# A change to a kernel

A Trainium2 kernel in raw Bass. Each change is traced through the code before it is run; then its result is given, and at the end why.

## The inputs

From the reference program:

~~~python
kernel_name = 'mk_hybrid_d2_jaxref_r4_1bf1d2'
~~~

The reference program's inputs, by name, type and shape:

~~~text
L0_attn_a_x: float32 [8, 512, 256]
L0_attn_a_Wq: float32 [256, 256]
L0_attn_a_Wk: float32 [256, 256]
L0_attn_a_Wv: float32 [256, 256]
L0_attn_a_Wproj: float32 [256, 256]
L0_attn_a_lq1: float32 [16]
L0_attn_a_lk1: float32 [16]
L0_attn_a_lq2: float32 [16]
L0_attn_a_lk2: float32 [16]
L0_attn_b_gamma_h: float32 [256]
L0_attn_b_wq_h: float32 [256, 512]
L0_attn_b_wkv_h: float32 [256, 1024]
L0_attn_b_wo_h: float32 [512, 256]
L0_attn_b_ln_g: float32 [256]
L0_attn_b_ln_b: float32 [256]
L0_attn_b_wqkv_l: float32 [256, 1536]
L0_attn_b_wo_l: float32 [512, 256]
L0_attn_b_rt_q: float32 [256]
L0_attn_b_rt_kv: float32 [256]
L0_ffn_router_w: float32 [256, 8]
L0_ffn_router_b: float32 [8]
L0_ffn_sw1: float32 [256, 512]
L0_ffn_sb1: float32 [512]
L0_ffn_sw2: float32 [512, 256]
L0_ffn_sb2: float32 [256]
L0_ffn_rw1: float32 [8, 256, 512]
L0_ffn_rb1: float32 [8, 512]
L0_ffn_rw2: float32 [8, 512, 256]
L0_ffn_rb2: float32 [8, 256]
L1_attn_a_W_in: float32 [1024, 256]
L1_attn_a_conv_w: float32 [512, 1, 4]
L1_attn_a_conv_b: float32 [512]
L1_attn_a_W_x: float32 [32, 512]
L1_attn_a_W_dt: float32 [16, 512]
L1_attn_a_b_dt: float32 [16]
L1_attn_a_A_log: float32 [16]
L1_attn_a_D: float32 [512]
L1_attn_a_W_out: float32 [256, 512]
L1_attn_b_Wq: float32 [256, 256]
L1_attn_b_bq: float32 [256]
L1_attn_b_Wk: float32 [256, 256]
L1_attn_b_bk: float32 [256]
L1_attn_b_Wv: float32 [256, 256]
L1_attn_b_bv: float32 [256]
L1_attn_b_Wo: float32 [256, 256]
L1_attn_b_bo: float32 [256]
L1_ffn_w_gate: float32 [704, 256]
L1_ffn_w_up: float32 [704, 256]
L1_ffn_w_down: float32 [256, 704]
~~~

## The kernel

This version passes the check below. Parts that the changes do not touch are left out, as marked.

~~~python
import math
from contextlib import ExitStack
import numpy as np
import concourse.bass as bass
from concourse import mybir
F32 = mybir.dt.float32
F32R = mybir.dt.float32r
BF16 = mybir.dt.bfloat16
U32 = mybir.dt.uint32
ALU = mybir.AluOpType
ACT = mybir.ActivationFunctionType
AX = mybir.AxisListType
P = 128
B, T, C = 8, 512, 256
# ... lines 15 to 18 left out
def bcast(ap, axis, n):
    a = ap.unsqueeze(axis)
    shape = list(a.shape)
    shape[axis] = n
    return a.to_broadcast(shape)
# ... lines 24 to 67 left out
def normalise(core, dve, b, xn_ready):
    for t in range(NT):
        last = core.nc.vector.tensor_scalar(core.xn[:, t, :], core.res[:, b, t, :], core.mv[:, b, t, 0:1],
                                            core.rstd[:, b, t:t + 1], ALU.subtract, ALU.mult)
# ... lines 72 to 78 left out
DA_H = 8
DA_D = C // DA_H // 2
# ... lines 81 to 89 left out
def diff_attention(core, w, a, spill, beside):
    nc, ps = core.nc, core.ps
    NH = 2 * DA_H
    NS = B * NH
    RING, CHUNKS = 5, 4
    S_BANK, AV_BANK, ODD_BANK, NODD = 0, 3, 5, 3
    place_of = (0, 640, 1024, 512)
    units = ((0, T), (T, 2 * T), (2 * T, 2 * T + 2 * P))
    table = [(-30, "x", 0), (-30, "x", 1), (-27, "qk", 0), (-26, "qk", 1), (-25, "qk", 2), (-24, "qk", 3),
             (-17, "turn", 0), (-16, "turn", 1), (-15, "v", 0), (-14, "turn", 2), (-14, "v", 1), (-13, "turn", 3),
             (29, "heads", 0), (29, "heads", 1), (31, "out", 0), (32, "out", 1)]
    table += [(2 * hv + 5, "back", hv) for hv in range(DA_H)]
    vector_table = [(-33, "normal", 0), (-28, "xlo", 0), (-25, "sum", 0), (-24, "sum", 1), (-23, "sum", 2), (-22, "sum", 3),
                    (-20, "rms", 0), (-20, "rope", 0), (-19, "rope", 1), (-19, "rope", 2), (-18, "rope", 3),
                    (20, "mean", 0), (21, "centre", 0), (22, "square", 0), (23, "var", 0), (27, "scale", 0)]
    scalar_table = [(-21, "rms", 0), (27, "std", 0)]
    pool_table = [(-29, "xhi", 0), (-26, "square", 0), (-25, "square", 1), (-24, "square", 2), (-23, "square", 3),
                  (-20, "swap", 0), (-19, "swap", 1), (-19, "swap", 2), (-18, "swap", 3),
                  (-9, "stack", 0), (-9, "stack", 1), (-1, "stack", 2), (-1, "stack", 3)]
    def spread(jobs):
        slots = {}
        for b in range(B):
            for at, kind, i in jobs:
                slots.setdefault(NH * b + at, []).append((kind, b, i))
# ... lines 114 to 122 left out
    with own, ctx:
        def sb(name, shape, dt=F32):
            return ctx.enter_context(nc.sbuf_tensor("da_" + name, shape, dt))
# ... lines 126 to 132 left out
        qk, sq, rot = sb("qk", [P, NT, 2 * C]), sb("sq", [P, 2 * C]), sb("rot", [P, 2, 2 * C])
        ssum, srcp = sb("ssum", [P, NT, 2 * NH]), sb("srcp", [P, NT, 2 * NH])
# ... lines 135 to 140 left out
        rr, t1, t2 = sb("rr", [P, 2, NT, 2]), sb("t1", [P, NT, 32]), sb("t2", [P, NT, 32])
        att, attsq = sb("att", [P, 2, NT, DA_H, 32]), rot[:, :, :].rearrange("p n (h d) -> p (n h) d", d=32)
# ... lines 143 to 145 left out
        lams, nlam, lprod = sb("lams", [P, 4]), sb("nlam", [P, 1]), sb("lprod", [P, 2, DA_D])
        s_std, s_lam, s_ready, s_w, s_whi = (sem(x) for x in ("std", "lam", "ready", "w", "whi"))
        s_xn, s_raw, s_xhi, s_xlo, s_qkv, s_v, s_sq, s_sum, s_rms, s_qn, s_swap, s_rope, s_thi, s_hl = (
            sem(x) for x in ("xn", "raw", "xhi", "xlo", "qkv", "v", "sq", "sum", "rms", "qn", "swap", "rope", "thi", "hl"))
        s_s, s_e, s_tri, s_av, s_osb, s_att, s_var, s_std2, s_ln, s_outT = (
            sem(x) for x in ("s", "e", "tri", "av", "osb", "att", "var", "std2", "ln", "outT"))
# ... lines 152 to 161 left out
        with nc.Block() as block:
            @block.sync
            def _(sp):
                sp.dma_start(raw_wqk, a["da_wqk"].rearrange("(c p) n -> p c n", p=P)).then_inc(s_w, 16)
                sp.dma_start(raw_wv, a["da_wv"].rearrange("(c p) n -> p c n", p=P)).then_inc(s_w, 16)
                for b in range(B):
                    for i in range(CHUNKS):
# ... lines 169 to 172 left out
                        for par in range(2):
                            for slot, src in enumerate((hi, lo, hi) if i % 2 == 0 else (hi, hi, lo)):
                                rows = spill[i, par, DA_D * slot:DA_D * slot + DA_D]
                                sp.dma_start(rows.rearrange("d (p t) -> (d p) t", t=T),
                                             src[64 * par:64 * par + 64, n % 2, :].bitcast(F32)).then_inc(s_spill[i], 16)
# ... lines 178 to 265 left out
            def _(act):
                def exponentials(n):
                    if n >= RING:
                        act.wait_ge(s_av, (n - RING) // 2 + 1)
                    for u, (c0, c1) in enumerate(units):
                        act.wait_ge(s_s, 3 * n + u + 1)
                        nc.scalar.activation(pt[:, n % RING, c0:c1], ps[:, S_BANK + (3 * n + u) % 3, 0:c1 - c0], ACT.Exp,
                                             scale=1.0 / math.sqrt(DA_D)).then_inc(s_e, 1)
                def heads_out(hv):
# ... lines 275 to 277 left out
                    nc.scalar.copy(osb[:, hv % 2, :], ps[:, AV_BANK + hv % 2, :]).then_inc(s_osb, 1)
                def empty(job):
# ... lines 280 to 284 left out
                    if kind == "x":
# ... lines 286 to 289 left out
                        nc.scalar.copy(raw[:, i, :], bank).then_inc(s_raw, 1)
                        act.drain().then_inc(free, 1)
                    if kind == "qk":
# ... lines 293 to 296 left out
                        nc.scalar.copy(qk[:, i, :], bank).then_inc(s_qkv, 1)
# ... lines 298 to 304 left out
                    if kind == "turn":
# ... lines 306 to 308 left out
                        nc.scalar.copy(hi[:, n % 2, :], bank).then_inc(s_thi, 1)
                    if kind == "heads":
                        act.wait_ge(s_xlo, min(b + 4, B))
                        nc.scalar.copy(outT[:, i, :], bank).then_inc(s_outT, 1)
                        act.drain().then_inc(free, 1)
                def root(kind, b):
                    if kind == "rms":
                        act.wait_ge(s_sum, NT * (b + 1))
                        nc.scalar.activation(ssum[:, :, :], ssum[:, :, :], ACT.Sqrt, bias=core.rms_eps[:, :],
                                             scale=1.0 / DA_D).then_inc(s_rms, 1)
# ... lines 319 to 323 left out
                nc.scalar.copy(wqk[0][:, :, :], raw_wqk).then_inc(s_whi, 1)
                nc.scalar.copy(wv[0][:, :, :], raw_wv).then_inc(s_whi, 1)
# ... lines 326 to 338 left out
            def _(dve):
                def groups(x):
                    return x.rearrange("p (c d r) -> p c d r", d=DA_D, r=4)
                def empty(job):
                    kind, b, i = job
                    bank, free = bank_of(job), free_of(job)
                    if kind == "turn":
                        n = CHUNKS * b + i
                        dve.wait_ge(s_thi, n + 1)
                        nc.vector.tensor_tensor(lo[:, n % 2, :], bank, hi[:, n % 2, :].bitcast(F32),
                                                ALU.subtract).then_inc(s_hl, 1)
                        dve.drain().then_inc(free, 1)
                    if kind == "back":
                        r = i % 2
                        filled(dve, job)
                        sums = bank.rearrange("p (t s d) -> p t s d", t=NT, s=2)
                        nc.vector.reciprocal(rr[:, r, :, :], sums[:, :, :, 32])
                        dve.drain()
                        nc.vector.tensor_scalar(rr[:, r, :, 1:2], rr[:, r, :, 1:2], nlam[:, :], None, ALU.mult)
                        nc.vector.tensor_tensor(t1[:, :, :], sums[:, :, 0, 0:32], bcast(rr[:, r, :, 0], 2, 32), ALU.mult)
                        dve.drain()
                        nc.vector.tensor_tensor(t2[:, :, :], sums[:, :, 1, 0:32], bcast(rr[:, r, :, 1], 2, 32),
                                                ALU.mult).then_inc(free, 1)
                        dve.drain()
                        if i == 0 and b >= 2:
                            filled(dve, ("heads", b - 2, 1))
                        nc.vector.tensor_tensor(att[:, b % 2, :, i, :], t1[:, :, :], t2[:, :, :], ALU.add)
                    if kind == "out":
                        filled(dve, job)
                        nc.vector.tensor_tensor(core.res[:, b, 2 * i:2 * i + 2, :], bank.rearrange("p (t c) -> p t c", t=2),
                                                core.res[:, b, 2 * i:2 * i + 2, :], ALU.add).then_inc(free, 1)
                        if i == 1:
                            dve.drain()
                            token_stats(core, dve, b)
                def normal(b, i):
# ... lines 374 to 376 left out
                def low_x(b, i):
                    dve.wait_ge(s_xhi, b + 1)
                    nc.vector.tensor_tensor(xT[1][:, :, :], raw[:, :, :], xT[0][:, :, :].bitcast(F32),
                                            ALU.subtract).then_inc(s_xlo, 1)
                def sum_squares(b, t):
# ... lines 382 to 384 left out
                    nc.vector.reduce_sum(ssum[:, t, :].rearrange("p (c r) -> p c r", r=4),
                                         groups(sq[:, :]).rearrange("p c d r -> p c r d"),
                                         axis=AX.X).then_inc(s_sum, 1)
                def rms(b, i):
                    dve.wait_ge(s_rms, b + 1)
                    nc.vector.reciprocal(srcp[:, :, :], ssum[:, :, :])
                    dve.drain()
                def rope(b, t):
                    nc.vector.tensor_tensor(groups(qk[:, t, :]), groups(qk[:, t, :]),
                                            bcast(srcp[:, t, :].rearrange("p (c r) -> p c r", r=4), 2, DA_D), ALU.mult)
                    dve.drain().then_inc(s_qn, 1)
                    dve.wait_ge(s_swap, NT * b + t + 1)
                    nc.vector.tensor_tensor(qk[:, t, :].rearrange("p (c e) -> p c e", e=64),
                                            qk[:, t, :].rearrange("p (c e) -> p c e", e=64),
                                            bcast(w["da_cos"][:, t, :], 1, 8), ALU.mult)
                    dve.drain()
                    nc.vector.tensor_tensor(qk[:, t, :], qk[:, t, :], rot[:, t % 2, :], ALU.add).then_inc(s_rope, 1)
                def heads_of(b):
                    return att[:, b % 2, :, :, :].rearrange("p t h d -> p (t h) d")
# ... lines 404 to 409 left out
                def centre(b, i):
                    nc.vector.tensor_tensor(heads_of(b), heads_of(b), bcast(mean[:, :], 2, 32), ALU.subtract)
# ... lines 412 to 417 left out
                def rescale(b, i):
                    dve.wait_ge(s_std2, b + 1)
                    nc.vector.reciprocal(mean[:, :], var[:, :])
                    dve.drain()
                    nc.vector.tensor_scalar(mean[:, :], mean[:, :], 1.0 - DA_LAMBDA, None, ALU.mult)
                    dve.drain()
                    nc.vector.tensor_tensor(heads_of(b), heads_of(b), bcast(mean[:, :], 2, 32), ALU.mult).then_inc(s_ln, 1)
                jobs_of = {"normal": normal, "xlo": low_x, "sum": sum_squares, "rms": rms, "rope": rope,
                           "mean": mean_of, "centre": centre, "square": square, "var": variance, "scale": rescale}
                for x in vx:
                    nc.vector.memset(x[:, :, :, 32:33], 1.0)
                    nc.vector.memset(x[:, :, :, 33:64], 0.0)
                nc.vector.tensor_tensor(lprod[:, :, :], w["da_lq"][:, :, :], w["da_lk"][:, :, :], ALU.mult)
                dve.drain()
# ... lines 432 to 434 left out
                nc.vector.tensor_tensor(wqk[1][:, :, :], raw_wqk, wqk[0][:, :, :].bitcast(F32), ALU.subtract)
                nc.vector.tensor_tensor(wv[1][:, :, :], raw_wv, wv[0][:, :, :].bitcast(F32), ALU.subtract)
                dve.wait_ge(s_lam, 2)
                nc.vector.tensor_tensor(nlam[:, :], lams[:, 3:4], lams[:, 2:3], ALU.subtract)
                dve.drain()
                nc.vector.tensor_scalar(nlam[:, :], nlam[:, :], DA_LAMBDA, None, ALU.subtract)
                dve.drain().then_inc(s_ready, 1)
                for s in range(first_slot, last_slot):
                    for job in odd.get(s - 1, ()):
                        empty(job)
                    for kind, b, i in vector_jobs.get(s, ()):
                        jobs_of[kind](b, i)
            @block.gpsimd
            def _(pool):
                def triangle(n):
# ... lines 450 to 452 left out
                    nc.gpsimd.tensor_tensor(three, three, bcast(w["da_tri"][:, :], 1, 3), ALU.mult).then_inc(s_tri, 1)
# ... lines 454 to 460 left out
                def square(b, t):
# ... lines 462 to 464 left out
                    nc.gpsimd.tensor_tensor(sq[:, :], qk[:, t, :], qk[:, t, :], ALU.mult).then_inc(s_sq, 1)
                def swap(b, t):
                    pool.wait_ge(s_qn, NT * b + t + 1)
# ... lines 468 to 475 left out
                def stack(b, i):
# ... lines 477 to 480 left out
                    dst = (qT, kT)[i % 2][g]
                    for par in range(2):
                        pool.dma_start(dst[64 * par:64 * par + DA_ROWS, :, :],
                                       spill[i, par]).then_inc(s_stack[i], 16)
                jobs_of = {"xhi": high_x, "square": square, "swap": swap, "stack": stack}
# ... lines 486 to 500 left out
def experts(core, w, a, tag, load_next=None, shared_first=B):
# ... lines 502 to 509 left out
    for i, (kind, n) in enumerate(items):
        if kind != "pause":
            turned[i] = len(turned)
        if kind in ("route", "pause"):
# ... lines 514 to 523 left out
    with own, ctx:
        def sb(name, shape, dt=F32):
            return ctx.enter_context(nc.sbuf_tensor(f"{tag}_" + name, shape, dt))
# ... lines 527 to 536 left out
        chosen, before = sb("chosen", [P, NT, NE]), sb("before", [P, NT + 1, NE])
# ... lines 538 to 553 left out
        s_std, s_norm, s_xn, s_xT, s_xraw, s_xhi, s_xlo = (sem(n) for n in ("std", "norm", "xn", "xT", "xraw", "xhi", "xlo"))
# ... lines 555 to 557 left out
        s_h, s_g, s_hs, s_y, s_ysb, s_total, s_table, s_sum = (
            sem(n) for n in ("h", "g", "hs", "y", "ysb", "total", "table", "sum"))
# ... lines 560 to 566 left out
        normal = [i for i, (kind, n) in enumerate(items) if kind in ("shared", "route")]
# ... lines 568 to 580 left out
        with nc.Block() as block:
# ... lines 582 to 712 left out
            def _(act):
# ... lines 714 to 739 left out
                def high_w1(l):
# ... lines 741 to 743 left out
                    nc.scalar.copy(w1_parts[0][:, l % 2, :, :], w1_raw[:, :, :]).then_inc(s_w1hi, 1)
                def high_w2(l):
# ... lines 746 to 748 left out
                    nc.scalar.copy(w2_parts[0][:, l % 2, :, :], w2_raw[:, :, :]).then_inc(s_w2hi, 1)
# ... lines 750 to 765 left out
            def _(dve):
                def logits(b):
# ... lines 768 to 773 left out
                    nc.vector.tensor_tensor(lg[:, :, :], lg[:, :, :], bcast(mx[:, :], 2, NE),
                                            ALU.subtract).then_inc(s_lgs, 1)
# ... lines 776 to 851 left out
                def split_hidden(i, m):
# ... lines 853 to 858 left out
                    nc.vector.tensor_tensor(h_parts[1][:, n % 2, m, :], h_raw[:, m % 2, :],
                                            h_parts[0][:, n % 2, m, :].bitcast(F32), ALU.subtract).then_inc(s_hs, 1)
                def low_x(i):
                    n = number[i]
                    dve.wait_ge(s_xhi, n + 1)
                    nc.vector.tensor_tensor(x_parts[1][:, n % 2, :, :], x_raw[:, :, :],
                                            x_parts[0][:, n % 2, :, :].bitcast(F32), ALU.subtract).then_inc(s_xlo, 1)
                def take(i):
# ... lines 867 to 875 left out
                    for half in range(2):
# ... lines 877 to 879 left out
                        if kind == "unit":
                            nc.vector.tensor_tensor(y[:, pair_of, :], bank, bcast(b2[:, load_of[i] % 2, :], 1, 2),
                                                    ALU.add).then_inc(s_sum, 1)
                        else:
                            nc.vector.tensor_tensor(core.res[:, n, pair_of, :], bank, core.res[:, n, pair_of, :],
                                                    ALU.add).then_inc(s_sum, 1)
# ... lines 886 to 925 left out
            def _(pool):
# ... lines 927 to 932 left out
                def low_w(l, parts, raw, done, ready):
                    pool.wait_ge(ready, l + 1)
                    nc.gpsimd.tensor_tensor(parts[1][:, l % 2, :, :], raw[:, :, :], parts[0][:, l % 2, :, :].bitcast(F32),
                                            ALU.subtract).then_inc(done, 1)
# ... lines 937 to 969 left out
LB_H, LB_D, LB_W = 8, 64, 64
LB_SEL = 256
LB_I = LB_H * LB_D
LB_FC = LB_I // P
LB_ST = LB_SEL // P
LB_TP = T + 2 * LB_W
LB_KT = LB_TP // P
LB_NI = 6 * LB_FC
def routed_attention(core, w, a):
# ... lines 979 to 982 left out
    table = [(-17, "row", 0), (-15, "row", 1), (-12, "x", 0), (-12, "x", 1), (-8, "gather", 0), (-7, "q", 0),
             (-6, "k", 0), (-5, "gather", 1), (-4, "v", 0), (-3, "v", 1), (-2, "hqk", 0), (-2, "v", 2), (-1, "q", 1),
             (0, "hv", 0), (1, "k", 1), (2, "v", 3), (3, "hqk", 1), (7, "q", 2), (8, "k", 2), (9, "v", 4),
             (10, "hqk", 2), (11, "v", 5), (11, "q", 3), (12, "k", 3), (13, "place", 0), (13, "hv", 1),
             (14, "hqk", 3), (28, "hh", 0), (29, "y", 0), (30, "y", 1)]
    spare = [(-19, "dots", 0), (-15, "rank", 0), (-13, "rank", 1), (-10, "xlo", 0)]
# ... lines 989 to 1004 left out
    with own, ctx:
        def sb(name, shape, dt=F32):
            return ctx.enter_context(nc.sbuf_tensor("lb_" + name, shape, dt))
# ... lines 1008 to 1013 left out
        s1, s2, tmp = sb("s1", [P, B, NT]), sb("s2", [P, B, NT]), sb("tmp", [P, 2, B, NT])
        scol, rkc, junk = sb("scol", [P, 2, 2, NT]), sb("rkc", [P, 2, 2, NT]), sb("junk", [P, T], BF16)
        row = sb("row", [P, 2, T])
# ... lines 1017 to 1025 stand in the diff
        pq, pt = sb("pq", [P, RING, 2, 2 * P]), sb("pt", [P, RING, 4, P])
        loT, loTh = sb("loT", [P, LB_FC, T]), sb("loTh", [P, LB_FC, LB_SEL])
        hh = pair("hh", [P, LB_ST, C])
        raw_w = (loT[:, 0:2, :], loT[:, 2:4, :], loTh[:, :, :].rearrange("p (c n) k -> p c (n k)", c=KC))
        raw_mask = pt[:, 0:2, :, :].rearrange("p i n k -> p i (n k)")
        s_wl = [sem(f"wl{i}") for i in range(3)]
        s_std, s_ssq, s_rms, s_ready, s_ml, s_whi, s_wlo, s_wh = (
            sem(n) for n in ("std", "ssq", "rms", "ready", "ml", "whi", "wlo", "wh"))
        s_dots, s_row, s_prow, s_rank, s_hot, s_back, s_xl, s_raw, s_xhi, s_xlo, s_hnhi, s_hn = (
            sem(n) for n in ("dots", "row", "prow", "rank", "hot", "back", "xl", "raw", "xhi", "xlo", "hnhi", "hn"))
        s_gT, s_v, s_hv, s_qk, s_hqk, s_hhhi, s_hh = (
            sem(n) for n in ("gT", "v", "hv", "qk", "hqk", "hhhi", "hh"))
# ... lines 1038 to 1049 left out
        with nc.Block() as block:
# ... lines 1051 to 1053 left out
                for i in range(3):
                    sp.dma_start(raw_w[i], a["lb_wqkv"].rearrange("(c p) n -> p c n", p=P)
                                 [:, :, i * LB_I:(i + 1) * LB_I]).then_inc(s_wl[i], 16)
            @block.tensor
# ... lines 1058 to 1064 stand in the diff
                    if kind == "light":
                        if i == par == 0:
                            pe.wait_ge(s_qk, 2 * (LB_FC * b + m) + 2)
                        nc.tensor.matmul(bank, identb[:, :], maskb[:, i, :], start=True, stop=False)
                    elif par == 0:
                        pe.wait_ge(s_hqk, LB_FC * b + m + 1)
                    for t in range(2):
# ... lines 1072 to 1082 stand in the diff
                    kind = of(n)[2]
                    pe.wait_ge(s_p, n + 1)
                    if n >= 2:
                        pe.wait_ge(s_pt, n - 1)
# ... lines 1087 to 1092 left out
                def values(p):
                    b, m, kind, i, par = of(2 * p)
                    chunk, half = LB_FC * b + m, m // 2
                    pe.wait_ge(s_pt, 2 * p + 2)
                    if kind == "light" and i == 0:
                        pe.wait_ge(s_v, 6 * b + 3 * half + 3)
                        if chunk:
                            pe.wait_ge(s_loL, chunk)
                    if kind == "heavy":
                        pe.wait_ge(s_hv, 2 * b + half + 1)
                        if chunk:
                            pe.wait_ge(s_loH, chunk)
# ... lines 1105 to 1108 left out
                    for at, (tile, block0, width, col) in enumerate(steps):
                        for par in range(2):
                            d0 = (m % 2) * P + par * LB_D
                            src = v[:, half, tile, d0:d0 + LB_D] if kind == "light" else hv[:, half, tile, d0:d0 + LB_D]
# ... lines 1113 to 1118 left out
                def fill(job):
# ... lines 1120 to 1180 left out
                    if kind == "hh":
                        pe.wait_ge(s_loH, LB_FC * (b + 1))
# ... lines 1183 to 1186 left out
                    if kind == "y":
                        pe.wait_ge(s_loL, LB_FC * (b + 1))
# ... lines 1189 to 1211 left out
            def _(act):
                def split_weights(i):
                    act.wait_ge(s_wl[i], 16)
                    nc.scalar.activation(wqkv[0][:, :, i * LB_I:(i + 1) * LB_I], raw_w[i], ACT.Copy,
                                         scale=(LB_D ** -0.5 if i == 0 else 1.0)).then_inc(s_whi, 1)
# ... lines 1217 to 1224 left out
                def empty(job):
# ... lines 1226 to 1230 left out
                    chunk = LB_FC * b + i
                    filled(act, job)
                    if kind == "row":
# ... lines 1234 to 1237 left out
                        nc.scalar.copy(row[:, i, :], bank).then_inc(s_row, 1)
                        act.drain().then_inc(free, 1)
                    if kind == "place":
# ... lines 1241 to 1244 left out
                        nc.scalar.copy(row[:, 0, :], bank).then_inc(s_prow, 1)
# ... lines 1246 to 1252 left out
                    if kind == "gather":
                        if b:
                            filled(act, ("hqk", b - 1, LB_FC - 1))
                            filled(act, ("hv", b - 1, 1))
                        for c in range(KC):
                            last = nc.scalar.mul(gT[:, i, c, :], bank[:, c * LB_SEL:(c + 1) * LB_SEL],
                                                 w["lb_gamma"][:, c:c + 1])
                        last.then_inc(s_gT, 1)
                        act.drain().then_inc(free, 1)
# ... lines 1262 to 1275 stand in the diff
                        tiles = min(2, LB_KT - t0)
                        if b and i % 3 == 0:
                            act.wait_ge(s_av, 3 * (LB_FC * (b - 1) + 2 * half + 1) + 2)
                        nc.scalar.copy(v[:, half, t0:t0 + tiles, :],
                                       bank[:, 0:tiles * 2 * P].rearrange("p (t n) -> p t n", t=tiles)).then_inc(s_v, 1)
                        act.drain().then_inc(free, 1)
                    if kind == "hv":
                        if b:
                            act.wait_ge(s_av, 3 * (LB_FC * (b - 1) + 2 * i + 1) + 3)
                        nc.scalar.copy(hv[:, i, :, :], bank.rearrange("p (t n) -> p t n", t=LB_ST)).then_inc(s_hv, 1)
                        act.drain().then_inc(free, 1)
                    if kind == "hh":
                        if b:
                            filled(act, ("y", b - 1, 1))
                        nc.scalar.copy(hh[0][:, :, :], bank.rearrange("p (t c) -> p t c", t=LB_ST)).then_inc(s_hhhi, 1)
                def light_out(chunk):
                    b, m = divmod(chunk, LB_FC)
                    act.wait_ge(s_av, 3 * chunk + 2)
                    if b and m == 0:
                        filled(act, ("y", b - 1, 1))
                    nc.scalar.copy(loT[:, m, :], ps[:, AVL, :]).then_inc(s_loL, 1)
                def heavy_out(chunk):
                    b, m = divmod(chunk, LB_FC)
                    act.wait_ge(s_av, 3 * chunk + 3)
                    if b and m == 0:
                        filled(act, ("hh", b - 1, 0))
                    nc.scalar.copy(loTh[:, m, :], ps[:, AVH, 0:LB_SEL]).then_inc(s_loH, 1)
# ... lines 1303 to 1318 left out
            def _(dve):
                def split_weights(i):
                    dve.wait_ge(s_whi, i + 1)
                    nc.vector.scalar_tensor_tensor(wqkv[1][:, :, i * LB_I:(i + 1) * LB_I], raw_w[i],
                                                   LB_D ** -0.5 if i == 0 else 1.0,
                                                   wqkv[0][:, :, i * LB_I:(i + 1) * LB_I].bitcast(F32),
                                                   ALU.mult, ALU.subtract).then_inc(s_wlo, 1)
# ... lines 1326 to 1329 left out
                def reciprocals(n):
                    dve.wait_ge(s_e, n + 1)
                    nc.vector.reciprocal(rr[:, n % RING, :], sums[:, n % RING, :]).then_inc(s_r, 1)
# ... lines 1333 to 1338 left out
                def empty(job):
# ... lines 1340 to 1342 left out
                    if kind == "hh":
                        dve.wait_ge(s_hhhi, b + 1)
                        nc.vector.tensor_tensor(hh[1][:, :, :], bank.rearrange("p (t c) -> p t c", t=LB_ST),
                                                hh[0][:, :, :].bitcast(F32), ALU.subtract).then_inc(s_hh, 1)
                        dve.drain().then_inc(free, 1)
                    if kind == "y":
                        filled(dve, job)
                        nc.vector.tensor_tensor(core.res[:, b, 2 * i:2 * i + 2, :], bank.rearrange("p (t c) -> p t c", t=2),
                                                core.res[:, b, 2 * i:2 * i + 2, :], ALU.add).then_inc(free, 1)
# ... lines 1352 to 1354 left out
                def dots(b):
                    if b >= 2:
                        filled(dve, ("row", b - 2, 1))
                    for r in range(2):
                        for t in range(NT):
                            nc.vector.scalar_tensor_tensor(junk[:, 0:C], core.res[:, b, t, :], core.mv[:, b, t, 0:1],
                                                           w["lb_rt"][:, r, :], ALU.subtract, ALU.mult,
                                                           accum_out=scol[:, b % 2, r, t:t + 1])
                            dve.drain()
                    nc.vector.tensor_tensor(scol[:, b % 2, :, :], scol[:, b % 2, :, :], bcast(core.rstd[:, b, :], 1, 2),
                                            ALU.mult)
                    dve.drain().then_inc(s_dots, 1)
                def rank(b, r):
# ... lines 1368 to 1371 left out
                    for t in range(NT):
                        nc.vector.scalar_tensor_tensor(junk[:, :], row[:, r, :], scol[:, b % 2, r, t:t + 1],
                                                       w["lb_later"][:, T - P - t * P:2 * T - P - t * P],
                                                       ALU.subtract, ALU.is_gt, accum_out=rkc[:, b % 2, r, t:t + 1])
                        dve.drain()
                    dve.drain().then_inc(s_rank, 1)
                def low_x(b):
                    dve.wait_ge(s_xhi, b + 1)
                    nc.vector.tensor_tensor(xT[1][:, :, LB_W:LB_W + T], raw[:, :, :],
                                            xT[0][:, :, LB_W:LB_W + T].bitcast(F32), ALU.subtract).then_inc(s_xlo, 1)
                jobs_of = {"dots": lambda b, i: dots(b), "rank": rank, "xlo": lambda b, i: low_x(b)}
                nc.vector.memset(junk[:, :], 0.0)
                rstd_of_tokens(core, dve, s_std)
                nc.vector.tensor_tensor(s2[:, :, :], core.mv[:, :, :, 1], core.rstd[:, :, :], ALU.mult)
                dve.drain()
                nc.vector.tensor_tensor(s2[:, :, :], s2[:, :, :], core.rstd[:, :, :], ALU.mult)
                dve.drain().then_inc(s_ssq, 1)
# ... lines 1389 to 1394 stand in the diff
                dve.wait_ge(s_ml, 16)
                nc.vector.tensor_copy(maskb[:, :, :], raw_mask)
                dve.wait_ge(s_rms, 1)
# ... lines 1398 to 1406 left out
                for s in range(first_slot, last_slot):
# ... lines 1408 to 1415 left out
                    for kind, b, i in vector_jobs.get(s, ()):
                        jobs_of[kind](b, i)
# ... lines 1418 to 1421 left out
            def _(pool):
                def scale(n):
                    pool.wait_ge(s_r, n + 1)
                    nc.gpsimd.tensor_tensor(pq[:, n % RING, :, :], pq[:, n % RING, :, :],
                                            bcast(rr[:, n % RING, :], 2, 2 * P), ALU.mult).then_inc(s_p, 1)
# ... lines 1427 to 1442 left out
                def heavy_low(b):
                    nc.gpsimd.tensor_tensor(hn_lo[:, :, :], hn[:, :, :], hn_hi[:, :, :].bitcast(F32),
                                            ALU.subtract).then_inc(s_hn, 1)
                    pool.drain()
                def high_x(b):
# ... lines 1448 to 1450 left out
                    nc.gpsimd.tensor_copy(xT[0][:, :, LB_W:LB_W + T], raw[:, :, :]).then_inc(s_xhi, 1)
# ... lines 1452 to 1469 left out
                jobs_of = {"xl": lambda b, i: normal_rows(b), "hn": lambda b, i: heavy_rows(b),
# ... lines 1471 to 1483 left out
def state_space(core, w):
# ... lines 1485 to 1487 left out
    with own, ctx:
        def sb(name, shape, dt=F32):
            return ctx.enter_context(nc.sbuf_tensor("mb_" + name, shape, dt))
# ... lines 1491 to 1525 left out
        with nc.Block() as block:
# ... lines 1527 to 1623 left out
            def _(act):
# ... lines 1625 to 1627 left out
                with act.Fori(0, B) as b:
                    act.wait_ge(s_xT, b + 1)
                    nc.scalar.copy(core.xnT[:, :, :], ps[:, 0:2, :]).then_inc(s_xnT, 1)
                    for m in range(MB_EC):
                        act.wait_ge(s_xi, b * MB_EC + m + 1)
                        nc.scalar.copy(xi[:, m, HALO:HALO + T], ps[:, 2 + m, :]).then_inc(s_xic, 1)
# ... lines 1634 to 1649 left out
                    for t in range(NT):
                        act.wait_ge(s_utp, b * NT + t + 1)
                        nc.scalar.copy(ut[:, t, :], ps[:, (5, 6, 7, 5)[t], :]).then_inc(s_ut, 1)
# ... lines 1653 to 1657 left out
                    nc.scalar.copy(bst[:, :, :], ps[:, 1, :].rearrange("p (t q) -> p t q", t=NT)).then_inc(s_bst, 1)
# ... lines 1659 to 1663 left out
            def _(dve):
# ... lines 1665 to 1670 left out
                with dve.Fori(0, B) as b:
# ... lines 1672 to 1682 left out
                    nc.vector.tensor_tensor(delta[:, :], rl[:, :], lp[:, :], ALU.add).then_inc(s_delta, 1)
# ... lines 1684 to 1714 left out
                    for i in range(NT):
                        if i < NT - 1:
# ... lines 1717 to 1719 left out
                            else:
                                nc.vector.scalar_tensor_tensor(hs[:, i % 2, :], hs[:, (i - 1) % 2, :],
                                                               fw[:, i * P + P - 1:i * P + P], ps[:, 4, :],
                                                               ALU.mult, ALU.add).then_inc(s_h, 1)
                            tile_m(i + 1)
                        nc.vector.scalar_tensor_tensor(v1[:, i % 2, :], w["mb_d"][:, :], cd[:, i:i + 1], ut[:, i, :],
                                                       ALU.add, ALU.mult)
                        dve.drain()
                        dve.wait_ge(s_yp, b * NT + i + 1)
                        nc.vector.tensor_tensor(v1[:, i % 2, :], v1[:, i % 2, :], ps[:, 6 + i % 2, :], ALU.add)
# ... lines 1730 to 1732 left out
                    add_to_residual(core, dve, b, ps[:, 0:2, :].rearrange("p a (t c) -> p (a t) c", t=2))
                    dve.drain()
F4_I = 704
# ... lines 1736 to 1741 stand in the diff
    dve.drain()
    nc.vector.tensor_reduce(sc, blocks(x), op=ALU.max, axis=AX.X, apply_absolute_value=True)
    dve.drain()
# ... lines 1745 to 1760 stand in the diff
    nc, ps = core.nc, core.ps
    ctx = ExitStack()
    own = Semaphores(nc)
    with own, ctx:
        def sb(name, shape, dt=F32):
            return ctx.enter_context(nc.sbuf_tensor("fw_" + name, shape, dt))
# ... lines 1767 to 1769 left out
        sc, inv = sb("sc", [P, n]), sb("inv", [P, n])
# ... lines 1771 to 1773 left out
        with nc.Block() as block:
            @block.vector
            def _(dve):
                dve.wait_ge(core.loaded["f4"], core.loads["f4"])
                for key, _ in kinds:
# ... lines 1779 to 1783 left out
                    fp4_round(core, dve, x, sc[:, 0:k], inv[:, 0:k], view(av), view(q)).then_inc(s_q, 1)
# ... lines 1785 to 1809 left out
            def _(act):
                done = 0
                for k, (_, key) in enumerate(kinds):
                    for i in range(F4_IC if k < 2 else KC):
                        act.wait_ge(s_tr, done + 1)
                        if k < 2:
                            full = P if i < F4_IC - 1 else F4_I - i * P
                            src = ps[:, done % 8, 0:2 * P].rearrange("p (c q) -> p c q", c=KC)[:, :, 0:full]
                            nc.scalar.copy(w[key][:, :, i * P:i * P + full], src).then_inc(s_cp, 1)
# ... lines 1819 to 1828 left out
def fp4_ffn(core, w, tag, store=None):
# ... lines 1830 to 1836 left out
    with own, ctx:
        def sb(name, shape, dt=F32):
            return ctx.enter_context(nc.sbuf_tensor(f"{tag}_" + name, shape, dt))
        def sem(name):
            return own.named(f"{tag}_" + name)
        W = F4_I + C
        both = sb("both", [P, 2, W])
        h, xn = both[:, :, 0:F4_I], both[:, :, F4_I:W]
        xT = sb("xT", [P, 2, KC, P])
        sc, inv = sb("sc", [P, W // F4_BLK]), sb("inv", [P, W // F4_BLK])
# ... lines 1847 to 1863 left out
        with nc.Block() as block:
# ... lines 1865 to 1917 left out
            def _(act):
                std_of_tokens(core, act, s_std)
                def copy_x(t, k):
                    act.wait_ge(s_xTp, t + 1)
                    nc.scalar.copy(xT[:, k, :, :], ps[:, 4, 0:C].rearrange("p (c q) -> p c q", c=KC)).then_inc(s_xT, 1)
# ... lines 1923 to 1926 left out
                def step(t, k):
# ... lines 1928 to 1932 left out
                    nc.scalar.copy(hT[0:64, k, 5, :], ps[0:64, 6, P:2 * P]).then_inc(s_hT, 1)
# ... lines 1934 to 1940 left out
            def _(dve):
# ... lines 1942 to 1956 left out
                def finish(t):
                    dve.wait_ge(s_y, t + 1)
                    nc.vector.tensor_tensor(res[:, t, :], ps[:, 7, 0:C], res[:, t, :], ALU.add).then_inc(s_res, 1)
# ... lines 1960 to 1982 left out
AB_H = 16
AB_D = C // AB_H
AB_ROWS = 48
def full_attention(core, w, x):
# ... lines 1987 to 2001 left out
        for at, (kind, ahead, i) in sorted(frame.items()):
# ... lines 2003 to 2012 left out
    with own, ctx:
        def sb(name, shape, dt=F32):
            return ctx.enter_context(nc.sbuf_tensor("ab_" + name, shape, dt))
# ... lines 2016 to 2022 left out
        t1 = sb("t1", [P, T])
        t2 = sb("t2", [P, 2, T])
# ... lines 2025 to 2031 left out
        rr = sb("rr", [P, NT, 4])
        att = sb("att", [P, NT, AB_H, AB_D])
# ... lines 2034 to 2049 left out
        with nc.Block() as block:
            @block.tensor
            def _(pe):
                def maxima(n):
                    b, g, qt, h = of(n)
# ... lines 2055 to 2192 left out
            def _(dve):
# ... lines 2194 to 2213 left out
                def turn(b, i):
# ... lines 2215 to 2226 left out
                for s in range(first_slot, last_slot):
                    n = s + LEAD
                    if 0 <= n < NS:
                        b, g, qt, h = of(n)
# ... lines 2231 to 2243 left out
            def _(pool):
                def normal(b):
# ... lines 2246 to 2265 left out
                def stack(b, i):
# ... lines 2267 to 2270 left out
                    dst = (qT, kT)[i % 2][b % 2]
# ... lines 2272 to 2335 left out
def network(nc, a, out, stages=range(1, 9)):
    ctx = ExitStack()
    with ctx:
# ... lines 2339 to 2347 left out
        def group(name, space, items):
# ... lines 2349 to 2352 left out
            for key, src in items:
                w[key] = space.enter_context(nc.sbuf_tensor("w_" + key, list(src.shape), F32))
                dst = w[key][tuple([slice(None)] * len(src.shape))]
# ... lines 2356 to 2438 left out
        for key, shape in (("f4_gT", [P, KC, F4_I]), ("f4_uT", [P, KC, F4_I]), ("f4_dT", [P, F4_IC, C])):
            w[key] = layer1.enter_context(nc.sbuf_tensor("w_" + key, shape, F32))
# ... lines 2441 to 2497 left out
def layout(x):
# ... lines 2499 to 2501 left out
    par, d, pair = np.meshgrid(np.arange(2), np.arange(AB_D), np.arange(4), indexing="ij")
# ... lines 2503 to 2578 left out
    turn = np.outer(inv.astype(f)[row % 32 // 4], np.arange(T, dtype=f)).astype(f)
# ... lines 2580 to 2593 left out
~~~

## The check

Each version is built for the chip and then run in the instruction-level simulator with its race detector on. The run must end, and the outputs must be finite and agree with the reference within bounds. A version can fail by a data race, a semaphore race, a deadlock, NaN or inf, wrong values, a read of memory that it has not written, or a refusal by the build. The simulator fills memory that was never written with NaN and refuses most reads of bytes that still belong to an earlier tile.

## Change 1, to the kernel above

~~~diff
--- before.py
+++ after.py
@@ -1017,9 +1017,9 @@
         xl, hn, (hn_hi, hn_lo) = sb("xl", [P, NT, C]), core.xn, pair("hn", [P, NT, C])
         raw = core.xnT
         xT = pair("xT", [P, KC, LB_TP])
-        q, k = sb("q", [P, 2, T]), sb("k", [P, 2, LB_TP])
+        q, k = sb("q", [P, 2, 2, T]), sb("k", [P, 2, LB_TP])
         v, hv = sb("v", [P, 2, LB_KT, LB_I // 2]), sb("hv", [P, 2, LB_ST, LB_I // 2])
-        hqk = sb("hqk", [P, 2, 2, LB_SEL])
+        hq, hk = sb("hq", [P, 2, 2, LB_SEL]), sb("hk", [P, 2, LB_SEL])
         oh, back = sb("oh", [P, NT, LB_SEL], F32R), sb("back", [P, LB_ST, T], F32R)
         gT = sb("gT", [P, 2, KC, LB_SEL])
         nmx, sums, rr = sb("nmx", [P, RING, 2]), sb("sums", [P, RING, 2]), sb("rr", [P, RING, 2])
@@ -1058,7 +1058,7 @@
             def _(pe):
                 def scores(n):
                     b, m, kind, i, par = of(n)
-                    r0, c = LB_D * par, (LB_FC * b + m) % 2
+                    c = (LB_FC * b + m) % 2
                     bank = ps[:, S_BANK + n % 2, :]
                     if n >= 2:
                         pe.wait_ge(s_e, n - 1)
@@ -1072,11 +1072,11 @@
                         part = bank[:, 2 * P * t:2 * P * t + 2 * P]
                         qt = 2 * i + t
                         if kind == "light":
-                            mine = q[r0:r0 + LB_D, c, qt * P:qt * P + P]
-                            keys = k[r0:r0 + LB_D, c, qt * P:qt * P + 2 * P]
+                            mine = q[:, c, par, qt * P:qt * P + P]
+                            keys = k[:, c, qt * P:qt * P + 2 * P]
                         else:
-                            mine = hqk[r0:r0 + LB_D, c, 0, t * P:t * P + P]
-                            keys = hqk[r0:r0 + LB_D, c, 1, :]
+                            mine = hq[:, c, par, t * P:t * P + P]
+                            keys = hk[:, c, :]
                         last = nc.tensor.matmul(part, mine, keys, start=(kind == "heavy"), stop=(kind == "heavy" or t == 1))
                     last.then_inc(s_s, 1)
                 def turn(n):
@@ -1262,14 +1262,18 @@
                     if kind in ("q", "k"):
                         if chunk >= 2:
                             act.wait_ge(s_s, 6 * (chunk - 2) + 4)
-                        dst = q[:, chunk % 2, :] if kind == "q" else k[:, chunk % 2, LB_W:LB_W + T]
-                        nc.scalar.copy(dst, bank).then_inc(s_qk, 1)
+                        if kind == "q":
+                            nc.scalar.copy(q[0:LB_D, chunk % 2, 0, :], bank[0:LB_D, :])
+                            nc.scalar.copy(q[LB_D:P, chunk % 2, 1, :], bank[LB_D:P, :]).then_inc(s_qk, 1)
+                        else:
+                            nc.scalar.copy(k[:, chunk % 2, LB_W:LB_W + T], bank).then_inc(s_qk, 1)
                         act.drain().then_inc(free, 1)
                     if kind == "hqk":
                         if chunk >= 2:
                             act.wait_ge(s_s, 6 * (chunk - 2) + 6)
-                        nc.scalar.copy(hqk[:, chunk % 2, :, :],
-                                       bank.rearrange("p (r n) -> p r n", r=2)).then_inc(s_hqk, 1)
+                        nc.scalar.copy(hq[0:LB_D, chunk % 2, 0, :], bank[0:LB_D, 0:LB_SEL])
+                        nc.scalar.copy(hq[LB_D:P, chunk % 2, 1, :], bank[LB_D:P, 0:LB_SEL])
+                        nc.scalar.copy(hk[:, chunk % 2, :], bank[:, LB_SEL:2 * LB_SEL]).then_inc(s_hqk, 1)
                         act.drain().then_inc(free, 1)
                     if kind == "v":
                         half, t0 = i // 3, 2 * (i % 3)
@@ -1389,6 +1393,9 @@
                 for x in xT:
                     for c0 in (0, LB_W + T):
                         nc.vector.tensor_copy(x[:, :, c0:c0 + LB_W], bcast(junk[:, 0:LB_W], 1, 2))
+                for x in (q, hq):
+                    nc.vector.memset(x[LB_D:P, :, 0, :], 0.0)
+                    nc.vector.memset(x[0:LB_D, :, 1, :], 0.0)
                 for c0 in (0, LB_W + T):
                     nc.vector.memset(k[:, :, c0:c0 + LB_W], 0.0)
                 nc.vector.tensor_copy(identb[:, :], core.ident[:, :])
@@ -1736,6 +1743,7 @@
 F4_IC = -(-F4_I // P)
 F4_BLK = 16
 F4_H = F4_I // 2
+ONE_BITS, MAGIC = 0x3F800000, 1.5 * 2.0 ** 22
 def fp4_round(core, dve, x, sc, inv, v, m):
     nc = core.nc
     blocks = lambda a: a.rearrange("p n (k e) -> p (n k) e", e=F4_BLK)
@@ -1745,16 +1753,15 @@
     nc.vector.tensor_scalar(sc, sc, 1.0 / 6.0, 1e-12, ALU.mult, ALU.max)
     dve.drain()
     nc.vector.reciprocal(inv, sc)
+    nc.vector.tensor_scalar(sc, sc, -1.0, None, ALU.mult)
     dve.drain()
     nc.vector.scalar_tensor_tensor(blocks(v), blocks(x), 1.0 - 2.0 ** -23, bcast(inv, 2, F4_BLK), ALU.mult, ALU.mult)
     dve.drain()
-    nc.vector.tensor_scalar(m.bitcast(U32), v.bitcast(U32), 0x7F800000, None, ALU.bitwise_and)
+    nc.vector.tensor_scalar(m.bitcast(U32), v.bitcast(U32), 0x7F800000, ONE_BITS, ALU.bitwise_and, ALU.max)
     dve.drain()
-    nc.vector.tensor_scalar(m, m, 1.0, 1.5 * 2.0 ** 22, ALU.max, ALU.mult)
+    nc.vector.scalar_tensor_tensor(v, m, MAGIC, v, ALU.mult, ALU.add)
     dve.drain()
-    nc.vector.tensor_tensor(v, v, m, ALU.add)
-    dve.drain()
-    nc.vector.tensor_tensor(v, v, m, ALU.subtract)
+    nc.vector.scalar_tensor_tensor(v, m, MAGIC, v, ALU.mult, ALU.subtract)
     dve.drain()
     return nc.vector.tensor_tensor(blocks(x), blocks(v), bcast(sc, 2, F4_BLK), ALU.mult)
 def fp4_weights(core, w):
~~~

### Trace

1. The hunks in order.
- Buffers: `q` goes from `[P, 2, T]` to `[P, 2, 2, T]`. `hqk` splits into `hq` `[P, 2, 2, 256]` and `hk` `[P, 2, 256]`.
- `scores`: `r0` goes, and the chunk slot `c` stays.
- `scores` operands: all 128 partitions of `q`/`hq` at index `par`, against all 128 of `k`/`hk`.
- ScalarE `empty`: two half copies for "q"; three copies for "hqk"; semaphores `s_qk`, `s_hqk`, `free`.
- VectorE preamble: four memsets of the unused halves of `q` and `hq`.
- `ONE_BITS` and `MAGIC` constants.
- `fp4_round`: `sc` is negated after `reciprocal`, the max moves into the mask instruction, and two `scalar_tensor_tensor` replace three instructions.

2. Space. `q` grows by 2·512·4 = 4096 bytes per partition. `hqk` took 4096; `hq` plus `hk` take 4096 + 2048. The growth is 6144 bytes. Several allocations and the resident weights are left out, so no total can be formed, and nothing printed shows an overflow.

3. Who writes each byte of `q`? For slot c, plane 0: partitions 0–63 by `nc.scalar.copy(q[0:LB_D, chunk % 2, 0, :], bank[0:LB_D, :])`, and 64–127 by `memset(x[LB_D:P, :, 0, :], 0.0)`. Plane 1: partitions 64–127 by the second copy, and 0–63 by `memset(x[0:LB_D, :, 1, :], 0.0)`. Both memsets span both values of c. `hq` repeats this with 256 columns. The halves are disjoint, so no copy destroys a zero and the memsets need no repetition per chunk. Source and destination partitions match in every copy, and starts 0 and 64 are quadrant starts.

4. Does the longer contraction give the old sum? For par=1, `q[:, c, 1, ...]` is zero on 0–63 and head data on 64–127; `keys` is all of `k[:, c, ...]`. The sum is the old 64-row product plus zeros. That needs finite keys on the other half. `copy(k[:, chunk % 2, LB_W:LB_W + T], bank)` writes all 128 partitions, and the edge memset covers columns 0–63 and 576–639 on all partitions. The last light window is 384:640, inside `LB_TP` = 640. `hk` receives `bank[:, 256:512]`, again all partitions, and that is the r=1 half of the old rearrangement. No NaN enters through 0·NaN.

5. Does PSUM accumulation survive? The light path still has `matmul(bank, identb, maskb, start=True, stop=False)`, then t=0 into columns 0:256 and t=1 into 256:512 without start. The mask matmul sets the bits of the entire bank. In the heavy path each t has start. The second start clears the first half's bits, but not its data, and nothing accumulates there afterwards. K is 128 in both operands, M is 128 and N 256: legal. With every matmul starting at row 0, different row tiles cannot meet in one bank.

6. Are the memsets finished before the first read? They stand beside the `k` edge memset and before `tensor_copy(identb)` and the `maskb` copy. The first light score reads those two as well, so it needs a signal issued later than the memsets. The lines that send and receive it are left out. VectorE is strict FIFO by the Trainium skill's TensorE page, so a completion signal behind `maskb` also covers the memsets. The heavy score of a chunk follows its light ones on a TensorE stream whose matmuls run in program order. The printed lines expose no earlier reader.

7. Semaphore counts. "q" still increments `s_qk` once, on its second copy, and "k" once. Scores of chunk 0 wait for 2, of chunk 1 for 4, and of the last chunk, 31, for 64. "hqk" increments once on its third copy; chunk 0 waits for 1 and chunk 31 for 32. Can the last copy signal while an earlier one is unfinished? The skill describes ScalarE as strict FIFO with completion-attached increments. The gather path has the same form, with `last.then_inc(s_gT, 1)` after several multiplications. `free` still comes after `act.drain()`.

8. Slot reuse. Chunk 2 writes slot 0 after `s_s` ≥ 6·0+4 for "q"/"k": light scores 0–3 are then complete. "hqk" waits for 6, covering heavy scores 4 and 5. Chunk 31 waits for 178 and 180, covering chunk 29. The waits precede every one of the split copies. No new cycle: no wait was added.

9. `fp4_round`, first part. `reciprocal(inv, sc)` is followed with no drain by `tensor_scalar(sc, sc, -1.0, None, ALU.mult)`. Is the in-place write a race? It is write-after-read on one VectorE queue, and likely safe here. The hazard in the skill's VectorE warning is read-after-write, and `sc` was drained before both. The next drain covers `inv` and the new `sc` before they are read.

10. The fused mask: `tensor_scalar(m.bitcast(U32), v.bitcast(U32), 0x7F800000, ONE_BITS, ALU.bitwise_and, ALU.max)`. Values first. Masked patterns have zero mantissa and are sign-free. For |v|=0.5 the pattern is 0x3F000000 and the max gives 0x3F800000 = 1.0; for 4.0, 0x40800000 stays. If the max treats them as integers converted to fp32, each has at most eight significant bits and is exact. If it treats raw patterns as fp32, positive floats order the same way. Both readings agree with the old `max(m, 1.0)`.

11. Is a bitwise op0 with an arithmetic op1 legal? The scalar-operand page describes a bit-vector mode with raw immediates, and mentions an fp32 ADD on raw patterns inside a uOp program. Whether the built-in `tensor_scalar` may combine the classes, the Trainium skill does not say. This stays the open risk of a build refusal; the printed lines do not decide it.

12. The rounding pair. First `v' = m*MAGIC + v`; m is a power of two, so the product is exact and equals the old m·1.5·2^22. Then `m*MAGIC - v'` gives minus the old difference. Example: v=2.6, m=2: MAGIC·2 = 12582912, spacing 1, so v' = 12582915 and the result is −3. Multiplied by `-sc` it gives +3·sc, as before. `m` no longer holds the product, but both uses form it again. Each read-after-write has a drain between: after the mask, after the add and after the subtract.

13. Does a later reader expect positive `sc`? `fp4_round` recomputes `sc` by `tensor_reduce` with absolute value at the start of each call, after a drain. The printed callers pass it as scratch; no other read is printed. Exact zeros may change sign, which is numerically equal.

14. Weighing. The attention change closes on coverage, counts and reuse. The arithmetic closes on values and drains. The riskiest new access by data is the full-partition read of `q`, closed by two of the four memsets plus the two half copies. The largest remaining doubt is the bitwise/max pairing, a possible refusal with no support in the printed lines. The forecast is a pass, held with moderate confidence.

Verdict before the run: it passes the check (chance of passing: 62 in 100).

### Result

The version was refused by the build.

~~~text
AssertionError: tensor_scalar: op0=bitwise_and and op1=max pair a bitwise op with an arithmetic op; both must be bitwise or both arithmetic (bypass pairs with either)
  line 2476, in network: fp4_weights(core, w)
  line 1782, in fp4_weights: @block.vector
  line 1791, in _: fp4_round(core, dve, x, sc[:, 0:k], inv[:, 0:k], view(av), view(q)).then_inc(s_q, 1)
  line 1760, in fp4_round: nc.vector.tensor_scalar(m.bitcast(U32), v.bitcast(U32), 0x7F800000, ONE_BITS, ALU.bitwise_and, ALU.max)
~~~

## Trying a fix

Step 11 named this risk: line 1760 pairs `op0=bitwise_and` with `op1=max`, and the build demands both bitwise or both arithmetic. The clamp needs its own arithmetic instruction on `m` as fp32, drained on both sides, leaving the two `MAGIC` instructions and negated `sc` intact.

~~~diff
--- before.py
+++ after.py
@@ -1744,5 +1744,5 @@
 F4_BLK = 16
 F4_H = F4_I // 2
-ONE_BITS, MAGIC = 0x3F800000, 1.5 * 2.0 ** 22
+MAGIC = 1.5 * 2.0 ** 22
 def fp4_round(core, dve, x, sc, inv, v, m):
     nc = core.nc
@@ -1758,5 +1758,7 @@
     nc.vector.scalar_tensor_tensor(blocks(v), blocks(x), 1.0 - 2.0 ** -23, bcast(inv, 2, F4_BLK), ALU.mult, ALU.mult)
     dve.drain()
-    nc.vector.tensor_scalar(m.bitcast(U32), v.bitcast(U32), 0x7F800000, ONE_BITS, ALU.bitwise_and, ALU.max)
+    nc.vector.tensor_scalar(m.bitcast(U32), v.bitcast(U32), 0x7F800000, None, ALU.bitwise_and)
+    dve.drain()
+    nc.vector.tensor_scalar(m, m, 1.0, None, ALU.max)
     dve.drain()
     nc.vector.scalar_tensor_tensor(v, m, MAGIC, v, ALU.mult, ALU.add)
~~~

The mask returns to its accepted single bitwise form, and the clamp uses only `max`. A drain separates mask from clamp, and the existing drain separates clamp from the first `MAGIC` instruction. No semaphore count or buffer changes. The refused build may have hidden an overflow from the 6144 added bytes per partition, or an objection to the undrained overwrite of `sc` after `reciprocal`. No such objection shows in the printed lines, so a pass is likely. Chance of passing: 77 in 100.

The patched version passed the check.

The pass confirms that separating mask and clamp cures the fault, and that the negated `sc`, both `MAGIC` instructions and the attention change pass the check together; no hunk was run alone, nor the patched version on a chip. It gives up the mask-clamp fusion: from mask to second `MAGIC` instruction there are four, as before change 1, plus the negation. The printed lines show no second mixed pair.

## Why change 1 failed

In `tensor_scalar`, `op0` and `op1` must both be bitwise or both arithmetic, and bypass pairs with either; the rule comes from the build's assertion. Before the change the mask stood alone with `None`, and `ALU.max, ALU.mult` formed an arithmetic pair in an instruction of its own, so no instruction mixed the classes.

On a chip. The build refuses this version, so no program exists and nothing reaches a chip.

The trace in hindsight. Step 11 reached the deciding line, asked whether a bitwise `op0` may stand with an arithmetic `op1`, and left it open. Step 14 then forecast a pass although it found no support for the pairing in the printed lines.

Step 10 had proved only that two readings of `max` give the same values; that says nothing of legality. Needing two readings was itself a sign. The Trainium skill's page on DVE scalar operands says that in bit-vector mode streams and scalars pass as raw bits, whereas a pointer scalar is otherwise converted to fp32 on load, as a stream element is. One instruction was being asked for both treatments, while the old code kept them apart.

The run of the patched version bears out the value argument of step 12 for the two `MAGIC` instructions, within the check's bounds. It does not test step 10's argument: the patch clamps `m` as fp32 in its own instruction, and a `max` inside the mask instruction never ran. Its race detector raised no objection to the undrained overwrite of `sc` that step 9 judged safe. The 6144 bytes of growth in step 2 did not stop the build.

To carry over. When a VectorE `tensor_scalar` has two operations, for instance after two instructions are fused into one, check the class of both: one bitwise and one arithmetic, in either order, are refused by the build even where the values would agree, and bypass pairs with either class.
